# A change to a kernel

A Trainium2 kernel in Tile. Each change is traced through the code before it is run; then its result is given, and at the end why.

## The inputs

The reference program's inputs, by name, type and shape:

~~~text
x: float32 [8, 1024, 512]
cond_1024: float32 [8, 512]
L0_cond_base_layer: float32 [512, 512]
L0_cond_w1: float32 [512, 512]
L0_cond_b1: float32 [512]
L0_cond_w2: float32 [512, 8192]
L0_cond_b2: float32 [8192]
L0_cond_ln_g: float32 [512]
L0_cond_ln_b: float32 [512]
L1_cond_weight: float32 [512, 512]
~~~

## The kernel

This version passes the check below.

~~~python
from contextlib import ExitStack
import concourse.bass as bass
import concourse.tile as tile
from concourse import mybir
from concourse._compat import with_exitstack
F32 = mybir.dt.float32
F32R = mybir.dt.float32r
AF = mybir.ActivationFunctionType
ALU = mybir.AluOpType
AX = mybir.AxisListType
PSUM = bass.MemoryType.PSUM
P = 128
NB = 8
NT = 1024
D = 512
KC = D // P
HT = 512
NHALF = NT // HT
HD = D // 2
LN_EPS = 1e-5
D_EPS = 1e-8
SCALE = float(1.0 / D ** 0.5)
NFILL = 4
WARM = 12
@with_exitstack
def cond_resid_kernel(ctx: ExitStack, tc: tile.TileContext, small, cond, condrows, consts,
                      weight, w1, baseT, base, b2rows, w2, x, out):
    nc = tc.nc
    def mm(*args, **kw):
        tc.keep_in_program_order(nc.tensor.matmul(*args, **kw))
    def turn(*args):
        tc.keep_in_program_order(nc.tensor.transpose(*args))
    pin = tc.keep_in_program_order
    class InOrder:
        on = True
        def __init__(self, engine):
            self.engine = engine
        def __getattr__(self, op):
            f = getattr(self.engine, op)
            return lambda *a, **kw: pin(f(*a, **kw)) if InOrder.on else f(*a, **kw)
    ve, se, sy = InOrder(nc.vector), InOrder(nc.scalar), InOrder(nc.sync)
    ppool = ctx.enter_context(tc.tile_pool(name="ppool", bufs=2))
    big = ctx.enter_context(tc.tile_pool(name="big", bufs=9))
    dram = ctx.enter_context(tc.tile_pool(name="dram", bufs=1, space=bass.MemoryType.DRAM))
    acc = ctx.enter_context(tc.tile_pool(name="acc", bufs=4, space=PSUM))
    making = ctx.enter_context(ExitStack())
    cp = making.enter_context(tc.tile_pool(name="cp", bufs=1))
    npool = making.enter_context(tc.tile_pool(name="npool", bufs=2))
    setup = ctx.enter_context(ExitStack())
    misc = setup.enter_context(tc.tile_pool(name="misc", bufs=2, space=PSUM))
    xps = setup.enter_context(tc.tile_pool(name="xps", bufs=1, space=PSUM))
    sp = setup.enter_context(tc.tile_pool(name="sp", bufs=1))
    def big_tile(name, dtype=F32):
        return big.tile([P, KC, D], dtype, tag="big", name=name)
    w_sb = cp.tile([P, KC, D], F32, name="w_sb")
    b_raw = big_tile("b_raw")
    sm = cp.tile([P, 44 + P], F32, name="sm")
    scr = big_tile("scr")
    cnd, ae, xab, drow = scr[:NB, 0, :], scr[:NB, 1, :], scr[:, 2, :], scr[:, 3, :]
    sy.dma_start(sm, small)
    sy.dma_start(cnd, cond)
    for at in (slice(0, 2), slice(2, 4)):
        sy.dma_start(w_sb[:, at, :], weight[:, at, :])
        sy.dma_start(b_raw[:, at, :], baseT[:, at, :])
    w1_sb = big_tile("w1_sb")
    sy.dma_start(w1_sb, w1)
    cst = cp.tile([P, consts.shape[1]], F32, name="cst")
    lng, lnb, b1 = sm[:, 0:4], sm[:, 4:8], sm[:, 8:12]
    condT = sm[:, 12:44].rearrange("p (k b) -> p k b", b=NB)
    ident = sm[:, 44:44 + P]
    neg_a, neg_t, neg_d, neg_u, upper = (cst[:, 2 * P + i:2 * P + i + 1] for i in range(5))
    onehot = cst[:, 2 * P + 5:2 * P + 5 + 2]
    mask = cst[:, 2 * P + 5 + NB:2 * P + 5 + NB + 4]
    zero = sp.tile([P, P], mybir.dt.bfloat16, name="zero")
    ve.memset(zero, 0.0)
    warm = misc.tile([P, D], F32, tag="misc", name="warm")
    def keep_warm(count):
        for _ in range(count):
            mm(warm.rearrange("p (a c) -> p a c", c=P), zero,
               zero.unsqueeze(1).to_broadcast([P, D // P, P]), start=True, stop=True)
    keep_warm(WARM)
    eps_d = cp.tile([P, 1], F32, name="eps_d")
    ve.memset(eps_d, D_EPS)
    eps_l = cp.tile([NB, 1], F32, name="eps_l")
    ve.memset(eps_l, LN_EPS)
    root = cp.tile([NB, 1], F32, name="root")
    se.activation(root, eps_l, AF.Sqrt)
    hT = sp.tile([P, KC, 2, 32], F32, name="hT")
    nc.gpsimd.memset(hT, 0.0)
    bh = cp.tile([P, KC, D], F32R, name="bh")
    bl = cp.tile([P, KC, D], F32R, name="bl")
    wsq = big_tile("wsq")
    ysT = cp.tile([P, KC, NB], F32, name="ysT")
    ysq = sp.tile([P, KC, 4, NB], F32, name="ysq")
    def right_tiles(name):
        h = npool.tile([P, 2, D], F32R, tag="nh", name=f"nh_{name}")
        l = npool.tile([P, 2, D], F32R, tag="nl", name=f"nl_{name}")
        return h, l
    right0 = [right_tiles(f"0_{j}") for j in range(2)]
    n0 = [tuple(t[:, k % 2, :] for t in right0[k // 2]) for k in range(KC)]
    def round_yw(k):
        se.mul(n0[k][0], w_sb[:, k, :], ysT[:, k, 0:1])
    def rest_yw(k):
        h, l = n0[k]
        ve.scalar_tensor_tensor(l, w_sb[:, k, :], ysT[:, k, 0:1], h.bitcast(F32),
                                           ALU.mult, ALU.subtract)
    def twice_i(k):
        blk = b_raw[:, k, k * P:(k + 1) * P]
        ve.scalar_tensor_tensor(blk, ident, 2.0, blk, ALU.mult, ALU.add)
    def round_b(k, lo=0, hi=D, by=se.copy):
        (by(bh[:, k, lo:hi], b_raw[:, k, lo:hi]))
    def rest_b(k):
        ve.tensor_sub(bl[:, k, :], b_raw[:, k, :], bh[:, k, :].bitcast(F32))
    def square_w(k):
        se.activation(wsq[:, k, :], w_sb[:, k, :], AF.Square)
    def newton_rsqrt(v, sd, shape, name):
        r = sp.tile(shape, F32, name=f"r_{name}")
        ve.reciprocal(r, sd)
        t = sp.tile(shape, F32, name=f"t_{name}")
        ve.tensor_mul(t, r, r)
        ve.tensor_mul(t, t, v)
        ve.tensor_scalar(t, t, -0.5, 1.5, ALU.mult, ALU.add)
        return r, t
    ve.tensor_scalar_mul(ysT, condT, SCALE)
    st = sp.tile([NB, 6], F32, name="st")
    ve.bn_stats(st, cnd)
    mv = sp.tile([NB, 2], F32, name="mv")
    ve.bn_aggr(mv, st)
    sd = sp.tile([NB, 1], F32, name="sd")
    se.activation(sd, mv[:, 1:2], AF.Sqrt, bias=eps_l)
    round_yw(0)
    ve_l = sp.tile([NB, 1], F32, name="ve_l")
    ve.tensor_scalar(ve_l, mv[:, 1:2], 1.0, LN_EPS, ALU.mult, ALU.add)
    r, t = newton_rsqrt(ve_l, sd, [NB, 1], "l")
    rstd = sp.tile([NB, 1], F32, name="rstd")
    ve.tensor_mul(rstd, r, t)
    ve.tensor_scalar(ae, cnd, mv[:, 0:1], rstd, ALU.subtract, ALU.mult)
    round_yw(1)
    twice_i(0)
    round_b(0, 0, P, ve.tensor_copy)
    round_b(0, P, D)
    twice_i(1)
    round_b(1)
    rest_yw(0)
    rest_b(0)
    rest_yw(1)
    rest_b(1)
    for k in range(KC):
        square_w(k)
    ysr = ysT.unsqueeze(2).to_broadcast([P, KC, 4, NB])
    ve.tensor_mul(ysq, ysr, ysr)
    def base_mms(ps, c, k, nhl, last):
        h, l = nhl
        for i, (s, m) in enumerate(((bh, h), (bh, l), (bl, h))):
            mm(ps, s[:, k, c * P:(c + 1) * P], m, start=(k == 0 and i == 0),
               stop=(last and k == KC - 1 and i == 2))
    pg = [acc.tile([P, D], F32, tag="acc", name=f"pg_{c}") for c in range(KC)]
    def first_base(k, cs=range(KC)):
        for c in cs:
            base_mms(pg[c], c, k, n0[k], True)
    q = {0: big_tile("q_0")}
    def keep_first(cs):
        for c in cs:
            se.copy(q[0][:, c, :], pg[c])
    def tmp_tile(name, shape=(P, D), dtype=F32):
        t = npool.tile([P, 2, D], dtype, tag="n", name=name, bufs=4)
        return t[:, 0, :]
    class RowsProduct:
        def __init__(self, lhsT, rhs, name):
            self.pq = misc.tile([P, D], F32, tag="misc", name=f"pq_{name}")
            for j in range(KC):
                mm(self.pq[32 * j:32 * j + 32, :], lhsT[:, j].rearrange("p m b -> p (m b)"),
                   rhs[:, j, :], start=True, stop=True)
            self.name = name
        def keep(self):
            self.q = tmp_tile(f"q_{self.name}")
            se.copy(self.q, self.pq)
        def turn(self):
            self.pt = misc.tile([P, KC, P], F32, tag="misc", name=f"pt_{self.name}")
            for o in range(KC):
                turn(self.pt[:, o, :], self.q[:, o * P:(o + 1) * P], ident)
        def sums(self):
            s = sp.tile([P, KC, NB], F32, name=f"s_{self.name}")
            for o in range(KC):
                ve.tensor_reduce(
                    s[:, o, :], self.pt[:, o, :].rearrange("p (j m b) -> p m b j", j=KC, m=4)[:, 0],
                    AX.X, ALU.add)
            return s
    pa = misc.tile([P, KC, NB], F32, tag="misc", name="pa")
    for k in range(KC):
        turn(pa[:, k, :], ae[:, k * P:(k + 1) * P], ident[:NB, :NB])
    keep_warm(5)
    for i, (s, m) in enumerate(((bh, n0[0][0]), (bh, n0[0][1]), (bl, n0[0][0]))):
        for c in range(KC):
            mm(pg[c], s[:, 0, c * P:(c + 1) * P], m, start=(i == 0), stop=False)
    aeT = sp.tile([P, KC, 4, NB], F32, name="aeT")
    ve.tensor_mul(aeT, pa.unsqueeze(2).to_broadcast([P, KC, 4, NB]),
                  lng.unsqueeze(2).unsqueeze(3).to_broadcast([P, KC, 4, NB]))
    ve.tensor_add(aeT, aeT, lnb.unsqueeze(2).unsqueeze(3).to_broadcast([P, KC, 4, NB]))
    round_yw(2)
    twice_i(2)
    round_b(2)
    twice_i(3)
    round_yw(3)
    rest_yw(2)
    rest_b(2)
    first_base(1, (0, 1))
    rv = RowsProduct(ysq, wsq, "v")
    rv.keep()
    round_b(3)
    first_base(1, (2, 3))
    rv.turn()
    rest_yw(3)
    rz = RowsProduct(aeT, w1_sb, "z")
    v = rv.sums()
    sv = sp.tile([P, KC, NB], F32, name="sv")
    se.activation(sv, v, AF.Sqrt, bias=eps_d)
    rz.keep()
    se.activation(root, root, AF.Gelu)
    ve.tensor_scalar(v, v, 1.0, D_EPS, ALU.mult, ALU.add)
    r, t = newton_rsqrt(v, sv, [P, KC, NB], "d")
    dT = tmp_tile("dT").rearrange("p (k m b) -> p k m b", k=KC, m=16)
    ve.tensor_mul(dT, r.unsqueeze(2).to_broadcast([P, KC, 16, NB]),
                  t.unsqueeze(2).to_broadcast([P, KC, 16, NB]))
    rest_b(3)
    first_base(2, (0, 1))
    rz.turn()
    z = rz.sums()
    ve.tensor_add(z, z, b1.unsqueeze(2).to_broadcast([P, KC, NB]))
    for r in range(2):
        se.activation(
            hT[:, :, r, :].rearrange("p k (u m b) -> p k u m b", u=2, m=2)[:, :, :, r],
            z.unsqueeze(2).to_broadcast([P, KC, 2, NB]), AF.Gelu)
    first_base(2, (2,))
    pdr = misc.tile([P, D], F32, tag="misc", name="pdr")
    for o in range(KC):
        turn(pdr[:, o * P:(o + 1) * P], dT[:, o].rearrange("p m b -> p (m b)"), ident)
    work = ppool.tile([P, KC, D], F32R, tag="pl", name="work")
    turns = [0]
    def work_tile():
        turns[0] += 1
        return work[:, turns[0] % KC, :]
    dh = work_tile()
    se.copy(dh, pdr)
    ve.tensor_copy(drow, pdr)
    d_out = dram.tile([NB, D], F32, name="d_out")
    nc.gpsimd.dma_start(d_out, drow[:NB, :])
    dst = sp.tile([P, D], F32R, name="dst")
    sel = sp.tile([P, 2, P], F32R, name="sel")
    onesb = sp.tile([P, 2, P], F32R, name="onesb")
    d_all = {}
    def bcast_d(b):
        pd = misc.tile([P, D], F32, tag="misc", name=f"pd_{b}")
        mm(pd, onesb[:, b, :], dst, start=True, stop=True)
        d_all[b] = pd
    def load_d(b):
        t = npool.tile([P, 2, D], F32, tag="d", name=f"d_{b}", bufs=1)
        for i in range(2):
            d_all[b + i] = t[:, i, :]
            nc.gpsimd.dma_start(t[:, i, :], d_out[b + i:b + i + 1, :].to_broadcast([P, D]))
    def n_half(b, j):
        n = npool.tile([P, 2, D], F32, tag="n", name=f"n_{b}_{j}", bufs=4)
        for kk in range(2):
            k = 2 * j + kk
            ve.scalar_tensor_tensor(n[:, kk, :], w_sb[:, k, :], ysT[:, k, b:b + 1],
                                           d_all[b], ALU.mult, ALU.mult)
        blk = n.rearrange("p k (c i) -> p (k c) i", i=P)[:, 2 * j:2 * j + 6:5, :]
        ve.tensor_add(blk, blk, ident.unsqueeze(1).to_broadcast([P, 2, P]))
        return n
    def round_right(n, name, wide=True):
        h, l = right_tiles(name)
        ats = (slice(0, 2),) if wide else (0, 1)
        for at in ats:
            se.copy(h[:, at, :], n[:, at, :])
        def rest():
            for at in ats:
                ve.tensor_sub(l[:, at, :], n[:, at, :], h[:, at, :].bitcast(F32))
            return h, l
        return rest
    def split_right(n, name):
        return round_right(n, name)()
    left = {1: (bh[:, 0:2, 0:HD], bl[:, 0:2, 0:HD]),
            2: (bh[:, 2:4, 0:HD], bl[:, 2:4, 0:HD]),
            4: (bh[:, 2:4, HD:D], bl[:, 2:4, HD:D])}
    sraw = {}
    a11, a21 = b_raw[:, 0:2, 0:HD], b_raw[:, 0:2, HD:D]
    a12, a22 = b_raw[:, 2:4, 0:HD], b_raw[:, 2:4, HD:D]
    def left_raw(i):
        if i == 5:
            sraw["s"] = big_tile("sraw").rearrange("p k (u i) -> p k u i", u=2)
        s1, s2, s3, s4 = (sraw["s"][:, u] for u in range(4))
        s, x, y, op = {5: (s1, a21, a22, ve.tensor_add), 6: (s2, s1, a11, ve.tensor_sub),
                       3: (s4, a12, s2, ve.tensor_sub), 7: (s3, a11, a21, ve.tensor_sub)}[i]
        op(s, x, y)
        h = cp.tile([P, 2, HD], F32R, name=f"sh_{i}")
        se.copy(h, s)
        sraw[i] = s, h
    def left_rest(i):
        s, h = sraw[i]
        l = cp.tile([P, 2, HD], F32R, name=f"sl_{i}")
        ve.tensor_sub(l, s, h.bitcast(F32))
        left[i] = h, l
    px = [xps.tile([P, D], F32, name=f"px_{h}") for h in range(2)]
    todo = [(h, r, k) for h in (1, 0) for r in range(2) for k in range(KC)]
    rows = ppool.tile([P, KC, D], F32, tag="ph", name="rows")
    crow, b2r = rows[:, 0, :], rows[:, 1:3, :]
    def w2_group():
        h, r, k = todo.pop(0)
        t = big_tile(f"w2_{h}_{r}_{k}")
        sy.dma_start(t, w2[h, r, k])
        if len(todo) == 15:
            sy.dma_start(cst, consts)
        if len(todo) == 8:
            sy.dma_start(crow, condrows)
            sy.dma_start(b2r, b2rows)
        for j in range(4):
            mm(px[h][32 * j:32 * j + 32, :], hT[:, k, r, :], t[:, j, :],
               start=(r == 0 and k == 0), stop=(r == 1 and k == KC - 1))
    def with_bias(h):
        ve.tensor_add(xab, px[h], b2r[:, h, :])
        return xab
    def split(src):
        hi, s = work_tile(), work_tile()
        se.copy(hi, src)
        ve.scalar_tensor_tensor(s, hi.bitcast(F32), neg_u, src, ALU.mult, ALU.add)
        return s
    kept = {}
    def stack(srcs, neg, name, g):
        ps = misc.tile([P, D], F32, tag="misc", name=f"ps_{name}{g}")
        for i, src in enumerate(srcs):
            mm(ps, sel[:, g, :], src, start=(i == 0), stop=(i == len(srcs) - 1))
        hi = work_tile()
        se.copy(hi, ps)
        def rest():
            s = sp.tile([P, D], F32R, name=f"st_{name}{g}")
            ve.scalar_tensor_tensor(s, hi.bitcast(F32), neg, ps, ALU.mult, ALU.add)
            kept[name, g] = dram.tile([P, D], F32R, name=f"kept_{name}{g}")
            nc.gpsimd.dma_start(kept[name, g], s)
            return s
        return rest
    def rank_t():
        xb = with_bias(1)
        by = tmp_tile("by")
        ve.scalar_tensor_tensor(by, crow, SCALE, xb, ALU.mult, ALU.mult)
        hi, s = work_tile(), work_tile()
        se.copy(hi, by)
        yield
        ve.scalar_tensor_tensor(s, hi.bitcast(F32), neg_u, by, ALU.mult, ALU.add)
        by = s.bitcast(F32)
        yield
        pb = misc.tile([P, KC, P], F32, tag="misc", name="pb")
        for k in range(KC):
            turn(pb[:, k, :], by[:, k * P:(k + 1) * P], ident)
        byT = work_tile().rearrange("p (k c) -> p k c", k=KC)
        se.copy(byT, pb)
        yield
        pt = misc.tile([P, D], F32, tag="misc", name="pt_t")
        for k in range(KC):
            for i, w in enumerate((wh, wl)):
                mm(pt, byT[:, k, :], w[:, k, :], start=(k == 0 and i == 0),
                   stop=(k == KC - 1 and i == 1))
        t = tmp_tile("t")
        ve.tensor_mul(t, pt, drow)
        ve.scalar_tensor_tensor(t, xb, upper, t, ALU.mult, ALU.add)
        th, tl = work_tile(), work_tile()
        se.copy(th, t)
        yield
        ve.tensor_sub(tl, t, th.bitcast(F32))
        yield
        for g in range(2):
            done = stack((th, tl), neg_t, "t", g)
            yield
            stt[g] = done()
            yield
    def times_d(b, c):
        ve.tensor_mul(q[b][:, c, :], q[b][:, c, :], d_all[b])
    def add_base():
        blk = q[0].rearrange("p k (c i) -> p (k c) i", i=P)[:, 0:16:5, :]
        ve.scalar_tensor_tensor(blk, ident.unsqueeze(1).to_broadcast([P, KC, P]), 2.0, blk,
                                ALU.mult, ALU.add)
        nc.gpsimd.dma_start(q[0], base, accum_op=ALU.add)
    def round_w(k):
        se.copy(wh[:, k, :], w_sb[:, k, :])
    def rest_w(k):
        ve.tensor_sub(wl[:, k, :], w_sb[:, k, :], wh[:, k, :].bitcast(F32))
    tm = {}
    def mask_t():
        tm[0] = sp.tile([P, D], F32R, name="tm_0")
        ve.tensor_scalar_mul(tm[0], stt[0].bitcast(F32), mask[:, 0:1])
    def rank_first(c):
        ps = misc.tile([P, D], F32, tag="misc", name=f"pr_0_{c}")
        mm(ps, sa[0][:, c * P:(c + 1) * P], tm[0], start=True, stop=True)
        ve.tensor_add(q[0][:, c, :], ps, q[0][:, c, :])
    fold = {}
    def load_rank(b):
        for name in ("a", "t"):
            g, i = divmod(b, 4)
            fold[name, b] = npool.tile([P, D], F32R, tag=f"f{name}", name=f"f{name}_{b}", bufs=2)
            for c in range(KC):
                nc.gpsimd.dma_start(fold[name, b][32 * c:32 * c + 32, :],
                                    kept[name, g][32 * i:32 * i + 32, :])
    def rank_term(b):
        ps = [acc.tile([P, D], F32, tag="acc", name=f"pr_{b}_{c}") for c in range(KC)]
        for c in range(KC):
            at = slice(32 * c, 32 * c + 32)
            mm(ps[c], fold["a", b][at, c * P:(c + 1) * P], fold["t", b][at, :],
               start=True, stop=True)
        for c in range(KC):
            ve.tensor_add(q[b][:, c, :], ps[c], q[b][:, c, :])
    class Base:
        def __init__(self, b):
            self.b, self.n, self.at, self.ps = b, [], 0, {}
        def add(self, hl):
            self.n += [(hl[0][:, kk, :], hl[1][:, kk, :]) for kk in range(2)]
        def units(self, count):
            if not self.at:
                q[self.b] = big_tile(f"q_{self.b}")
            for _ in range(count):
                j, c, kk = self.at // 8, self.at // 2 % KC, self.at % 2
                k = 2 * j + kk
                if k == 0:
                    self.ps[c] = acc.tile([P, D], F32, tag="acc", name=f"pq_{self.b}_{c}")
                base_mms(self.ps[c], c, k, self.n[k], True)
                if k == KC - 1:
                    se.copy(q[self.b][:, c, :], self.ps[c])
                self.at += 1
    class Pair:
        ORDER = (1, 2, 5, 6, 3, 7, 4)
        def __init__(self, b):
            self.b = b
            self.todo = [(p, s) for p in self.ORDER for s in range(2)]
            self.n, self.rest, self.right, self.bank = {}, {}, {}, {}
        def sums(self, p):
            n, b = self.n, self.b
            if p == 1:
                return n["t"]
            if p == 2:
                return n["21"]
            if p == 3:
                return n["22"]
            if p == 5:
                r, a, c = n["t"], n["12"], n["t"]
            elif p == 6:
                r, a, c = n["t"], n["22"], n["t"]
            elif p == 7:
                r, a, c = n["12"], n["22"], n["12"]
            else:
                r, a, c = n["21"], n["21"], n["t"]
            ve.tensor_sub(r, a, c)
            return r
        def make_n(self, p):
            if p in (1, 2, 5, 6):
                key, i, j = {1: ("t", 0, 0), 2: ("21", 0, 1), 5: ("12", 1, 0), 6: ("22", 1, 1)}[p]
                self.n[key] = n_half(self.b + i, j)
        def round(self, p):
            self.rest[p] = round_right(self.sums(p), f"{self.b}_p{p}")
        def finish(self, p):
            self.right[p] = self.rest[p]()
        def early(self, p):
            InOrder.on = True
            self.make_n(p)
            InOrder.on = False
        def prepare(self, p):
            self.round(p)
            self.finish(p)
        def product(self, p, s, bank, first):
            (lh, ll), (rh, rl) = left[p], self.right[p]
            at = slice(s * P, (s + 1) * P)
            for kk in range(2):
                for i, (a, m) in enumerate(((lh, rh), (lh, rl), (ll, rh))):
                    mm(bank, a[:, kk, at], m[:, kk, :], start=(first and kk == 0 and i == 0),
                       stop=(kk == 1 and i == 2), skip_group_check=not first)
        def unit(self):
            p, s = self.todo.pop(0)
            b, w, z = self.b, ("w", s), ("z", s)
            key = w if p in (1, 6, 7, 4) else z
            first = p in (1, 5, 2)
            if first:
                self.bank[key] = acc.tile([P, D], F32, tag="acc", name=f"pp_{b}_{p}_{s}")
            if (p, s) in ((1, 0), (6, 0)):
                i = b + (p == 6)
                q[i] = big_tile(f"q_{i}")
            bank = self.bank[key]
            self.product(p, s, bank, first)
            c11, c21 = q[b][:, s, :], q[b][:, 2 + s, :]
            c12, c22 = (q[b + 1][:, s, :], q[b + 1][:, 2 + s, :]) if b + 1 in q else (None, None)
            if p == 1:
                se.copy(c11, bank)
            elif p == 5:
                se.copy(c21, bank)
            elif p == 6:
                se.copy(c12, bank)
            elif p == 3:
                ve.tensor_add(c12, bank, c12)
            elif p == 7:
                se.copy(c22, bank)
                ve.tensor_add(c22, c22, c21)
            elif p == 2:
                ve.tensor_add(c11, bank, c11)
            else:
                se.copy(c21, bank)
        def units(self, count):
            for _ in range(count):
                self.unit()
    ph, pl = {}, {}
    def p_tiles(b):
        ph[b] = ppool.tile([P, KC, D], F32R, tag="ph", name=f"ph_{b}")
        pl[b] = ppool.tile([P, KC, D], F32R, tag="pl", name=f"pl_{b}")
    def split_p(b, j, part=None):
        at = slice(2 * j, 2 * j + 2)
        if part != 1:
            se.copy(ph[b][:, at, :], q[b][:, at, :])
        if part != 0:
            ve.tensor_sub(pl[b][:, at, :], q[b][:, at, :], ph[b][:, at, :].bitcast(F32))
    xs = {}
    raw = {}
    def load_x(b, h):
        raw[b, h] = big_tile(f"x_{b}_{h}")
        sy.dma_start(raw[b, h], x[b, h])
    def split_x(b, j, part=None):
        t = raw[b, j // 2][:, :, (j % 2) * 2 * P:(j % 2 + 1) * 2 * P]
        if part != 1:
            xs[b, j] = big.tile([P, 2, KC, 2 * P], F32R, tag="big", name=f"xs_{b}_{j}")
            se.copy(xs[b, j][:, 0], t)
        if part != 0:
            hi, lo = xs[b, j][:, 0], xs[b, j][:, 1]
            if b == 0 and j:
                se.mul(lo, hi.bitcast(F32), -1.0)
                nc.gpsimd.dma_start(lo, x[b, j // 2][:, :, (j % 2) * 2 * P:(j % 2 + 1) * 2 * P],
                                    accum_op=ALU.add)
            else:
                ve.tensor_sub(lo, t, hi.bitcast(F32))
    stt, sa = [None, None], [None, None]
    wh = ppool.tile([P, KC, D], F32R, tag="ph", name="wh")
    wl = ppool.tile([P, KC, D], F32R, tag="pl", name="wl")
    for k in range(2):
        round_w(k)
    rest_w(0)
    first_base(2, (3,))
    w2_group()
    nc.gpsimd.tensor_copy(onesb, onehot.unsqueeze(2).to_broadcast([P, 2, P]))
    nc.gpsimd.tensor_copy(sel, cst[:, 0:2 * P].rearrange("p (g c) -> p g c", g=2))
    ve.scalar_tensor_tensor(dst, dh.bitcast(F32), neg_d, drow, ALU.mult, ALU.add)
    rest_w(1)
    load_d(2)
    first_base(3, (0,))
    bcast_d(1)
    bcast_d(0)
    first_base(3, (1, 2, 3))
    base1, n1 = Base(1), {}
    def round1(j):
        n1[j] = round_right(n1[j], f"1_{j}", False)
    n1[0] = n_half(1, 0)
    round1(0)
    n1[1] = n_half(1, 1)
    keep_first((0, 1))
    round1(1)
    keep_first((2, 3))
    base1.add(n1[0]())
    for c in range(2):
        times_d(0, c)
    base1.add(n1[1]())
    for c in range(2, KC):
        times_d(0, c)
    w2_group()
    w2_group()
    for k in range(2, KC):
        round_w(k)
    base1.units(4)
    for k in range(2, KC):
        rest_w(k)
    two = Pair(2)
    two.make_n(1)
    w2_group()
    w2_group()
    base1.units(4)
    two.round(1)
    two.make_n(2)
    two.finish(1)
    left_raw(5)
    left_raw(6)
    w2_group()
    w2_group()
    base1.units(6)
    two.round(2)
    left_rest(5)
    left_raw(7)
    left_raw(3)
    w2_group()
    steps = rank_t()
    next(steps)
    left_rest(6)
    w2_group()
    next(steps)
    left_rest(7)
    base1.units(2)
    two.finish(2)
    two.unit()
    left_rest(3)
    w2_group()
    next(steps)
    two.make_n(5)
    two.round(5)
    w2_group()
    two.unit()
    next(steps)
    add_base()
    two.finish(5)
    next(steps)
    two.units(2)
    w2_group()
    next(steps)
    w2_group()
    next(steps)
    mask_t()
    two.unit()
    two.make_n(6)
    next(steps)
    two.round(6)
    w2_group()
    w2_group()
    next(steps)
    two.unit()
    two.finish(6)
    w2_group()
    load_x(0, 0)
    xa = (split(with_bias(0)),)
    two.round(3)
    two.units(2)
    done = stack(xa, neg_a, "a", 0)
    sa[0] = done()
    two.finish(3)
    two.round(7)
    two.unit()
    p_tiles(0)
    rank_first(0)
    rank_first(1)
    two.unit()
    split_p(0, 0, 0)
    rank_first(2)
    rank_first(3)
    split_p(0, 0, 1)
    split_p(0, 1)
    two.finish(7)
    split_x(0, 0)
    two.units(2)
    two.round(4)
    sa[1] = stack(xa, neg_a, "a", 1)()
    two.finish(4)
    split_x(0, 1)
    two.units(2)
    InOrder.on = False
    setup.close()
    po = ctx.enter_context(tc.tile_pool(name="po", bufs=4, space=PSUM))
    pools = {"o": making.enter_context(tc.tile_pool(name="opool", bufs=4))}
    def main(b, t):
        s = xs[b, t // 2]
        at = slice((t % 2) * P, (t % 2 + 1) * P)
        ps = po.tile([P, D], F32, tag="po", name=f"po_{b}_{t}")
        for c in range(KC):
            for i, (u, m) in enumerate(((0, ph[b]), (0, pl[b]), (1, ph[b]))):
                mm(ps, s[:, u, c, at], m[:, c, :],
                   start=(c == 0 and i == 0), stop=(c == KC - 1 and i == 2))
        o = pools["o"].tile([P, D], F32, tag="o", name=f"o_{b}_{t}")
        se.copy(o, ps)
        nc.scalar.dma_start(out[b, t * P:(t + 1) * P, :], o)
    class Seven:
        ORDER = (1, 5, 6, 2, 7, 3, 4)
        def __init__(self, b):
            self.b, self.left = b, {}
        def make_sums(self):
            b, late = self.b, pools["late"]
            t = late.tile([P, 4, 2, HD], F32R, tag="tl", name=f"tl_{b}", bufs=2)
            h = late.tile([P, 4, 2, HD], F32R, tag="th", name=f"th_{b}", bufs=2)
            raws = late.tile([P, 4, 2, HD], F32, tag="sums", name=f"traw_{b}", bufs=1)
            t1, t2, t3, t4 = (raws[:, i] for i in range(4))
            b11, b12 = q[b][:, 0:2, 0:HD], q[b][:, 0:2, HD:D]
            b21, b22 = q[b][:, 2:4, 0:HD], q[b][:, 2:4, HD:D]
            for o, x, y in ((t1, b12, b11), (t2, b22, t1), (t3, b22, b12), (t4, b21, t2)):
                ve.tensor_sub(o, x, y)
            for i in range(0, 4, 2):
                at = slice(i, i + 2)
                se.copy(h[:, at], raws[:, at])
                ve.tensor_sub(t[:, at], raws[:, at], h[:, at].bitcast(F32))
            self.right = {5: (h[:, 0], t[:, 0]), 6: (h[:, 1], t[:, 1]), 7: (h[:, 2], t[:, 2]),
                          4: (h[:, 3], t[:, 3])}
        def make_right(self):
            b = self.b
            p_tiles(b)
            for rows, cols in ((slice(0, 4), slice(0, HD)), (slice(2, 4), slice(HD, D))):
                se.copy(ph[b][:, rows, cols], q[b][:, rows, cols])
                ve.tensor_sub(pl[b][:, rows, cols], q[b][:, rows, cols],
                              ph[b][:, rows, cols].bitcast(F32))
            for p, rows, cols in ((1, slice(0, 2), slice(0, HD)), (2, slice(2, 4), slice(0, HD)),
                                  (3, slice(2, 4), slice(HD, D))):
                self.right[p] = ph[b][:, rows, cols], pl[b][:, rows, cols]
        def make_left(self, g):
            b, late = self.b, pools["late"]
            top, low = (raw[b, g][:, :, 2 * P * i:2 * P * (i + 1)] for i in range(2))
            a11, a12, a21, a22 = top[:, 0:2], top[:, 2:4], low[:, 0:2], low[:, 2:4]
            s = late.tile([P, 4, 2, 2 * P], F32R, tag="sl", name=f"sl_{b}_{g}", bufs=2)
            h = late.tile([P, 4, 2, 2 * P], F32R, tag="sh", name=f"sh_{b}_{g}", bufs=2)
            x = late.tile([P, 2, 2, 2 * P], F32R, tag="x22", name=f"x22_{b}_{g}", bufs=2)
            xa = big.tile([P, 2, KC, 2 * P], F32R, tag="big", name=f"xa_{b}_{g}")
            raws = late.tile([P, 4, 2, 2 * P], F32, tag="sums", name=f"sraw_{b}_{g}", bufs=1)
            s1, s2, s3, s4 = (raws[:, i] for i in range(4))
            self.left[g] = {5: (h[:, 0], s[:, 0]), 6: (h[:, 1], s[:, 1]), 7: (h[:, 2], s[:, 2]),
                            3: (h[:, 3], s[:, 3]), 4: (x[:, 0], x[:, 1]),
                            1: (xa[:, 0, 0:2], xa[:, 1, 0:2]), 2: (xa[:, 0, 2:4], xa[:, 1, 2:4])}
            def rest(two):
                ve.tensor_sub(s[:, two], raws[:, two], h[:, two].bitcast(F32))
            se.copy(xa[:, 0], top)
            se.copy(x[:, 0], a22)
            ve.tensor_add(s1, a21, a22)
            ve.tensor_sub(s2, s1, a11)
            yield
            se.copy(h[:, 0:2], raws[:, 0:2])
            ve.tensor_sub(s3, a11, a21)
            ve.tensor_sub(s4, a12, s2)
            yield
            se.copy(h[:, 2:4], raws[:, 2:4])
            ve.tensor_sub(xa[:, 1], top, xa[:, 0].bitcast(F32))
            yield
            rest(slice(0, 2))
            yield
            ve.tensor_sub(x[:, 1], a22, x[:, 0].bitcast(F32))
            yield
            rest(slice(2, 4))
            yield
        def product(self, g, p, banks, first):
            (lh, ll), (rh, rl) = self.left[g][p], self.right[p]
            for m in range(2):
                bank, at = (banks[0], m) if len(banks) == 1 else (banks[m], 0)
                for kk in range(2):
                    for i, (a, r) in enumerate(((lh, rh), (lh, rl), (ll, rh))):
                        mm(bank[:, at, :], a[:, kk, m * P:(m + 1) * P], r[:, kk, :],
                           start=(first and at == 0 and kk == 0 and i == 0),
                           stop=(kk == 1 and i == 2), skip_group_check=True)
        def part(self, g, steps=(), last=False):
            b, bank, steps = self.b, {}, iter(steps)
            o1, o2 = (pools["late"].tile([P, 2, D], F32, tag="o2", name=f"o{i}_{b}_{g}", bufs=3)
                      for i in range(2))
            for p in self.ORDER:
                key = {5: "z", 3: "z", 2: "v"}.get(p, "w")
                first = p in (1, 5, 2)
                if first:
                    pool, tag = (po, "po") if key == "z" else (acc, "acc")
                    bank[key] = [pool.tile([P, 2, HD], F32, tag=tag, name=f"s{key}{i}_{b}_{g}")
                                 for i in range(2 if key == "w" and last else 1)]
                self.product(g, p, bank[key], first)
                o, cols = {1: (o1, slice(0, HD)), 2: (o1, slice(0, HD)), 3: (o1, slice(HD, D)),
                           6: (o1, slice(HD, D)), 4: (o2, slice(0, HD)), 5: (o2, slice(HD, D)),
                           7: (o2, slice(HD, D))}[p]
                for m, u in enumerate(bank[key]):
                    u, to = (u, slice(0, 2)) if len(bank[key]) == 1 else (u[:, 0:1], slice(m, m + 1))
                    if p in (2, 3, 7):
                        ve.tensor_add(o[:, to, cols], u, o[:, to, cols])
                    else:
                        se.copy(o[:, to, cols], u)
                    if last and p in (2, 3, 7, 4):
                        self.store(se if p == 4 else sy, o, g, int(p in (4, 7)), to, cols)
                    elif p in (3, 4):
                        self.store(se, o, g, int(p == 4), to, slice(0, D))
                next(steps, None)
        def store(self, queue, o, g, half, ms, cols):
            at = g * HT + 2 * P * half
            queue.dma_start(
                out[self.b, at + P * ms.start:at + P * ms.stop, cols].rearrange("(m p) d -> p m d", p=P),
                o[:, ms, cols])
    def late_pools():
        making.close()
        pools["o"] = ctx.enter_context(tc.tile_pool(name="opool2", bufs=4))
        pools["late"] = ctx.enter_context(tc.tile_pool(name="late", bufs=1))
    NTT = NT // P
    after = {}
    def at(b, t, f, *args):
        after.setdefault((b, t), []).append((f, args))
    def new_pair(b):
        pairs[b] = Pair(b)
    pairs = {}
    place = lambda i: divmod(i, NTT)
    for b in range(1, 4):
        first = (b - 1) * NTT
        at(*place(max(0, 3 * b - 7)), load_rank, b)
        at(*place(3 * b - 1), rank_term, b)
        for j in range(2):
            at(*place(first + 3 + j), split_p, b, j)
    for b, spots in ((4, [11 + 3 * n // 4 for n in range(14)]), (6, [24 + 2 * n // 3 for n in range(14)])):
        first, end = spots[0], spots[-1] + 1
        at(*place(first - 9), load_d, b)
        at(*place(first - 6), new_pair, b)
        for n, p in enumerate(Pair.ORDER):
            spot = spots[2 * n]
            at(*place(spot - 5), lambda b=b, p=p: pairs[b].early(p))
            at(*place(spot - 2), lambda b=b, p=p: pairs[b].prepare(p))
        for spot in spots:
            at(*place(spot), lambda b=b: pairs[b].unit())
        at(*place(first + 2), load_rank, b)
        at(*place(first + 4), load_rank, b + 1)
        at(*place(end), rank_term, b)
        at(*place(end + 1), rank_term, b + 1)
    for b, spot in ((4, 27), (5, 33)):
        for j in range(2):
            at(*place(spot + j), split_p, b, j)
    sevens = [Seven(NB - 2), Seven(NB - 1)]
    def all_left(i, g):
        for _ in sevens[i].make_left(g):
            pass
    at(*place(36), late_pools)
    at(*place(38), sevens[0].make_sums)
    at(*place(41), sevens[0].make_right)
    at(*place(42), load_x, NB - 2, 0)
    at(*place(42), sevens[1].make_sums)
    at(*place(43), all_left, 0, 0)
    at(*place(46), load_x, NB - 2, 1)
    TILES = (NB - 2) * NTT
    for i in range(TILES):
        b, t = divmod(i, NTT)
        if t == 0 and i + NTT < TILES:
            p_tiles(b + 1)
        main(b, t)
        if t % 4 == 0 and i + 4 < TILES:
            load_x(*divmod(i // 4 + 1, NHALF))
        if t % 2 == 0 and i + 4 < TILES:
            split_x(*divmod(i // 2 + 2, NTT // 2))
        for f, args in after.get((b, t), ()):
            f(*args)
    InOrder.on = True
    load_x(NB - 1, 0)
    sevens[0].part(0, sevens[0].make_left(1))
    load_x(NB - 1, 1)
    sevens[1].make_right()
    sevens[0].part(1, sevens[1].make_left(0))
    sevens[1].part(0, sevens[1].make_left(1))
    sevens[1].part(1, last=True)
def kernel(**inputs):
    import numpy as np
    import concourse.bacc as bacc
    import concourse.tile as tile_
    from concourse.bass_utils import run_bass_kernel_spmd as run
    a = {k: np.asarray(v) for k, v in inputs.items()}
    f32 = np.float32
    def chunks(m):
        return np.ascontiguousarray(m.reshape(KC, P, -1).transpose(1, 0, 2))
    def cols(v):
        return v.reshape(KC, P).T
    cond = a["cond_1024"]
    small = np.concatenate(
        [cols(a["L0_cond_ln_g"]), cols(a["L0_cond_ln_b"]), cols(a["L0_cond_b1"]),
         cond.reshape(NB, KC, P).transpose(2, 1, 0).reshape(P, KC * NB),
         np.eye(P, dtype=f32)], axis=1)
    b2 = a["L0_cond_b2"].reshape(2, D, 4, 2)
    b2rows = np.zeros((4, 4, NB, 2, D), f32)
    b2rows[:, :2] = b2rows[:, 2:] = b2.transpose(2, 3, 0, 1)[:, :, None]
    b2rows = b2rows.reshape(P, 2, D)
    row = np.arange(P)
    rb, rm, rj = row % 8, (row // 8) % 4, row // 32
    rank = 2 * rj + rm % 2
    col = np.arange(P)
    ci, cs, cr = col // 32, (col // 8) % 4, col % 8
    consts = np.zeros((P, 2 * P + 5 + NB + 4), f32)
    for g in range(2):
        consts[:, g * P:(1 + g) * P] = ((rank[:, None] == cr[None])
                                        & (rb[:, None] == 4 * g + ci[None]))
    consts[:, 2 * P] = np.where(cs % 2 == 1, -1.0, 0.0)
    consts[:, 2 * P + 1] = np.where(cs >= 2, -1.0, 0.0)
    consts[:, 2 * P + 2] = np.where(row // 8 == 1, -1.0, 0.0)
    consts[:, 2 * P + 3] = np.where(rm >= 2, -1.0, 0.0)
    consts[:, 2 * P + 4] = rm < 2
    consts[:, 2 * P + 5:2 * P + 5 + NB] = (row[:, None] < 16) & (rb[:, None] == np.arange(NB)[None])
    consts[:, 2 * P + 5 + NB:] = row[:, None] // 32 == np.arange(4)[None]
    arrays = {
        "small": np.ascontiguousarray(small),
        "cond": np.ascontiguousarray(cond),
        "condrows": np.ascontiguousarray(np.broadcast_to(cond, (16, NB, D)).reshape(P, D)),
        "consts": consts,
        "weight": chunks(a["L1_cond_weight"]),
        "w1": chunks(a["L0_cond_w1"]),
        "baseT": chunks(a["L0_cond_base_layer"].T),
        "base": chunks(a["L0_cond_base_layer"]),
        "b2rows": b2rows,
        "w2": np.ascontiguousarray(
            a["L0_cond_w2"].reshape(KC, P, 2, D, 4, 2).transpose(2, 5, 0, 1, 4, 3)),
        "x": np.ascontiguousarray(
            a["x"].reshape(NB, NHALF, HT, KC, P).transpose(0, 1, 4, 3, 2)),
    }
    nc = bacc.Bacc("TRN2", target_bir_lowering=False, num_devices=1)
    args = [nc.dram_tensor(f"in_{n}", v.shape, mybir.dt.from_np(v.dtype), kind="ExternalInput").ap()
            for n, v in arrays.items()]
    o = nc.dram_tensor("out", (NB, NT, D), F32, kind="ExternalOutput").ap()
    with tile_.TileContext(nc) as tc:
        cond_resid_kernel(tc, *args, o)
    r = run(nc, [{f"in_{n}": v for n, v in arrays.items()}], core_ids=[0])
    return r.results[0]["out"]
~~~

## The check

Each version is built for the chip and then run in the instruction-level simulator with its race detector on. The run must end, and the outputs must be finite and agree with the reference within bounds. A version can fail by a data race, a semaphore race, a deadlock, NaN or inf, wrong values, a read of memory that it has not written, or a refusal by the build. The simulator fills memory that was never written with NaN and refuses most reads of bytes that still belong to an earlier tile. Tile gives a tile its slot at its first write; tiles of one tag take their slots in the order in which the code first writes them, while other ready work may be reordered; a deadlock over slots is found when the kernel is built.

## Change 1, to the kernel above

~~~diff
--- before.py
+++ after.py
@@ -93,8 +93,8 @@
     ysT = cp.tile([P, KC, NB], F32, name="ysT")
     ysq = sp.tile([P, KC, 4, NB], F32, name="ysq")
     def right_tiles(name):
-        h = npool.tile([P, 2, D], F32R, tag="nh", name=f"nh_{name}")
-        l = npool.tile([P, 2, D], F32R, tag="nl", name=f"nl_{name}")
+        h = npool.tile([P, 2, D], F32R, tag="nh", name=f"nh_{name}", bufs=3)
+        l = npool.tile([P, 2, D], F32R, tag="nl", name=f"nl_{name}", bufs=3)
         return h, l
     right0 = [right_tiles(f"0_{j}") for j in range(2)]
     n0 = [tuple(t[:, k % 2, :] for t in right0[k // 2]) for k in range(KC)]
@@ -387,26 +387,40 @@
     def mask_t():
         tm[0] = sp.tile([P, D], F32R, name="tm_0")
         ve.tensor_scalar_mul(tm[0], stt[0].bitcast(F32), mask[:, 0:1])
-    def rank_first(c):
-        ps = misc.tile([P, D], F32, tag="misc", name=f"pr_0_{c}")
-        mm(ps, sa[0][:, c * P:(c + 1) * P], tm[0], start=True, stop=True)
-        ve.tensor_add(q[0][:, c, :], ps, q[0][:, c, :])
-    fold = {}
+    def seed(b, c, ps):
+        se.copy(ps, q[b][:, c, :])
+    def take(b, c, ps):
+        se.copy(ph[b][:, c, :], ps)
+        ve.tensor_sub(pl[b][:, c, :], ps, ph[b][:, c, :].bitcast(F32))
+    def onto(ps, a, t):
+        mm(ps, a, t, start=False, stop=True, skip_group_check=True)
+    def rank_first(c, ps):
+        onto(ps, sa[0][:, c * P:(c + 1) * P], tm[0])
+    fold, pools = {}, {}
     def load_rank(b):
         for name in ("a", "t"):
             g, i = divmod(b, 4)
-            fold[name, b] = npool.tile([P, D], F32R, tag=f"f{name}", name=f"f{name}_{b}", bufs=2)
+            fold[name, b] = pools["fold"].tile([P, D], F32R, tag=f"f{name}", name=f"f{name}_{b}", bufs=2)
             for c in range(KC):
                 nc.gpsimd.dma_start(fold[name, b][32 * c:32 * c + 32, :],
                                     kept[name, g][32 * i:32 * i + 32, :])
-    def rank_term(b):
+    def rank_term(b, take_p=False):
         ps = [acc.tile([P, D], F32, tag="acc", name=f"pr_{b}_{c}") for c in range(KC)]
+        if take_p:
+            for c in range(KC):
+                seed(b, c, ps[c])
         for c in range(KC):
             at = slice(32 * c, 32 * c + 32)
-            mm(ps[c], fold["a", b][at, c * P:(c + 1) * P], fold["t", b][at, :],
-               start=True, stop=True)
+            a, t = fold["a", b][at, c * P:(c + 1) * P], fold["t", b][at, :]
+            if take_p:
+                onto(ps[c], a, t)
+            else:
+                mm(ps[c], a, t, start=True, stop=True)
         for c in range(KC):
-            ve.tensor_add(q[b][:, c, :], ps[c], q[b][:, c, :])
+            if take_p:
+                take(b, c, ps[c])
+            else:
+                ve.tensor_add(q[b][:, c, :], ps[c], q[b][:, c, :])
     class Base:
         def __init__(self, b):
             self.b, self.n, self.at, self.ps = b, [], 0, {}
@@ -470,7 +484,7 @@
                 for i, (a, m) in enumerate(((lh, rh), (lh, rl), (ll, rh))):
                     mm(bank, a[:, kk, at], m[:, kk, :], start=(first and kk == 0 and i == 0),
                        stop=(kk == 1 and i == 2), skip_group_check=not first)
-        def unit(self):
+        def unit(self, hold=None):
             p, s = self.todo.pop(0)
             b, w, z = self.b, ("w", s), ("z", s)
             key = w if p in (1, 6, 7, 4) else z
@@ -490,11 +504,16 @@
                 se.copy(c21, bank)
             elif p == 6:
                 se.copy(c12, bank)
+            elif p == 3 and hold is not None:
+                hold.append(lambda: ve.tensor_add(c12, bank, c12))
             elif p == 3:
                 ve.tensor_add(c12, bank, c12)
             elif p == 7:
                 se.copy(c22, bank)
-                ve.tensor_add(c22, c22, c21)
+                if hold is not None:
+                    hold.append(lambda: ve.tensor_add(c22, c22, c21))
+                else:
+                    ve.tensor_add(c22, c22, c21)
             elif p == 2:
                 ve.tensor_add(c11, bank, c11)
             else:
@@ -576,83 +595,90 @@
     base1.units(4)
     two.round(1)
     two.make_n(2)
+    two.round(2)
+    left_raw(5)
     two.finish(1)
-    left_raw(5)
     left_raw(6)
-    w2_group()
-    w2_group()
-    base1.units(6)
-    two.round(2)
     left_rest(5)
     left_raw(7)
     left_raw(3)
+    left_rest(6)
+    add_base()
+    w2_group()
+    w2_group()
+    base1.units(6)
     w2_group()
     steps = rank_t()
     next(steps)
-    left_rest(6)
+    left_rest(7)
     w2_group()
     next(steps)
-    left_rest(7)
     base1.units(2)
+    left_rest(3)
     two.finish(2)
     two.unit()
-    left_rest(3)
+    two.make_n(5)
     w2_group()
     next(steps)
-    two.make_n(5)
     two.round(5)
+    two.finish(5)
     w2_group()
     two.unit()
     next(steps)
-    add_base()
-    two.finish(5)
     next(steps)
+    two.make_n(6)
     two.units(2)
     w2_group()
     next(steps)
+    two.round(6)
     w2_group()
     next(steps)
     mask_t()
     two.unit()
-    two.make_n(6)
+    two.finish(6)
     next(steps)
-    two.round(6)
-    w2_group()
-    w2_group()
+    w2_group()
+    w2_group()
+    two.round(3)
     next(steps)
+    bank = [px[1], misc.tile([P, D], F32, tag="misc", name="pr_0_1")]
+    p_tiles(0)
+    for c in range(2):
+        seed(0, c, bank[c])
     two.unit()
-    two.finish(6)
+    two.finish(3)
     w2_group()
     load_x(0, 0)
     xa = (split(with_bias(0)),)
-    two.round(3)
     two.units(2)
     done = stack(xa, neg_a, "a", 0)
+    bank.append(px[0])
+    seed(0, 2, bank[2])
+    two.round(7)
     sa[0] = done()
-    two.finish(3)
-    two.round(7)
-    two.unit()
-    p_tiles(0)
-    rank_first(0)
-    rank_first(1)
-    two.unit()
-    split_p(0, 0, 0)
-    rank_first(2)
-    rank_first(3)
-    split_p(0, 0, 1)
-    split_p(0, 1)
+    bank.append(misc.tile([P, D], F32, tag="misc", name="pr_0_3"))
+    seed(0, 3, bank[3])
     two.finish(7)
+    held = []
+    two.unit(held)
+    for c in range(KC):
+        rank_first(c, bank[c])
+        take(0, c, bank[c])
     split_x(0, 0)
-    two.units(2)
+    two.unit(held)
+    two.unit(held)
+    two.unit(held)
+    sa[1] = stack(xa, neg_a, "a", 1)()
     two.round(4)
-    sa[1] = stack(xa, neg_a, "a", 1)()
     two.finish(4)
+    for f in held:
+        f()
     split_x(0, 1)
-    two.units(2)
     InOrder.on = False
     setup.close()
     po = ctx.enter_context(tc.tile_pool(name="po", bufs=4, space=PSUM))
-    pools = {"o": making.enter_context(tc.tile_pool(name="opool", bufs=4))}
+    pools["fold"] = making.enter_context(tc.tile_pool(name="folds", bufs=2))
+    pools["o"] = making.enter_context(tc.tile_pool(name="opool", bufs=4))
     def main(b, t):
         s = xs[b, t // 2]
         at = slice((t % 2) * P, (t % 2 + 1) * P)
@@ -779,12 +805,13 @@
         pairs[b] = Pair(b)
     pairs = {}
     place = lambda i: divmod(i, NTT)
-    for b in range(1, 4):
-        first = (b - 1) * NTT
-        at(*place(max(0, 3 * b - 7)), load_rank, b)
-        at(*place(3 * b - 1), rank_term, b)
-        for j in range(2):
-            at(*place(first + 3 + j), split_p, b, j)
+    at(*place(1), two.unit)
+    at(*place(2), two.unit)
+    for b, load, spot in ((1, 0, 3), (3, 1, 6), (2, 4, 9)):
+        at(*place(load), load_rank, b)
+        at(*place(spot), rank_term, b, b < 3)
+    for j in range(2):
+        at(*place(19 + j), split_p, 3, j)
     for b, spots in ((4, [11 + 3 * n // 4 for n in range(14)]), (6, [24 + 2 * n // 3 for n in range(14)])):
         first, end = spots[0], spots[-1] + 1
         at(*place(first - 9), load_d, b)
~~~

### Trace

1. Hunks in order.
- `right_tiles`: tags `nh` and `nl` go from 2 to 3 slots.
- `seed`, `take`, `onto` are new. `rank_first` takes a bank and accumulates with `start=False`. The fold tiles leave `npool` for `pools["fold"]`. `rank_term` gains `take_p`.
- `unit(hold)`: the additions of products 3 and 7 can be deferred.
- Setup sequence: rounds, `left_*`, `add_base` and `make_n` move. `px[1]`, `px[0]` and two `misc` tiles become the rank banks of batch 0, and `split_p(0, ..)` goes.
- A `folds` pool opens after `setup.close()`.
- Main schedule: two units of product 4 move to places 1 and 2, and `rank_term` runs for 1, 3, 2 at places 3, 6, 9.

2. Space. `npool` gains 2 tags × one 4096-byte slot = 8192 and loses `fa`, `ft` at 2 × 2 × 2048 = 8192, so the setup phase is unchanged. After `setup.close()`, `folds` 8192 plus `opool` 8192 = 16384 replace `sp`. `sp` holds: `zero` 256, `hT` 1024, `ysq` 512, `aeT` 512, five 128-byte tiles 640, `dst` 2048, `sel` 1024, `onesb` 1024, four `st_` tiles 8192, `tm_0` 2048, in all 17280 without the tiny ones. 16384 fits where 17280 did.

3. Do the deferred counts still agree? `w2_group` calls: 1, then 2 (3), 2 (5), 2 (7), 1 (8), then `steps = rank_t()`. The first eight groups are `h = 1`, so `px[1]` is whole before `with_bias(1)`. Later: 9, 10, 11, 12, 13, two more (15), and the 16th just before `load_x(0, 0)` and `with_bias(0)`. `rank_t` yields nine times. `next(steps)` also occurs nine times, and the seventh sets `stt[0]` just before `mask_t()`.

4. Accumulation onto a ScalarE seed is the central suspicion. `onto` uses `start=False` after `se.copy(ps, q...)`. The Trainium skill's PSUM page says ScalarE writes do not alter `has_written`; such a matmul adds only where an earlier matmul left the bit set, else it overwrites the seed. Each bank therefore needs its last TensorE history.
- `px[1]`, `px[0]`: `w2_group` writes each 32-partition quadrant over all 512 columns, with start only at `r == 0 and k == 0`. All bits are set.
- `misc` has two slots. The order is `pb` (transposes), `pt_t`, `ps_t0`, `ps_t1`, `pr_0_1`, `ps_a0`, `pr_0_3`, `ps_a1`. `pb` could leave only its last 128 columns marked, if each transpose starts afresh. But `ps_t0` and `ps_t1` both write [128, 512] after it with a `start` matmul, and so does `ps_a0`. Whichever slot `pr_0_1` or `pr_0_3` gets, all bits are set.
- `acc` at place 3: the last users are the four banks of `Pair(2)`, whose products stream `m[:, kk, :]`, 512 columns over 128 partitions. At place 9 the last user is `rank_term(3)` with `start=True`, again full width. Bits are set everywhere, so the seed is added to.

5. Reuse of the `px` banks. `seed(0, 0, px[1])` follows `with_bias(1)` in the first `next(steps)`; `px[0]` is seeded after `split(with_bias(0))`. Each read precedes the overwrite in code, and Tile orders accesses to one tile. ScalarE may write fp32 to PSUM. In `take` VectorE has one PSUM input and one SBUF input, which is legal.

6. Slots of `misc`: can a first write wait on a later release? `pr_0_1` needs `ps_t0` freed, by the seventh step. `ps_a0` needs `ps_t1`, freed by the ninth. `seed(0, 3, ..)` comes after `sa[0] = done()`, which frees `ps_a0`. `ps_a1` comes after all four `take` calls. No wait points forward.

7. Slots of `nh`/`nl` by three: order 0_0, 0_1, 1_0, 1_1, p1, p2, p5, p6, p3, p7, p4. `two.round(2)` needs 1_0, whose eight units are done by the second `base1.units(4)`. `round(5)` needs 1_1: 4+4+6+2 = 16 units precede it. `round(6)` needs p1's two units, both earlier; `round(3)` needs p2's; `round(7)` needs p5's; `round(4)` needs p6's. All precede, so moving `round(2)` ahead of `base1.units(6)` is covered by the third slot.

8. Slots of `n` (four): `t`, `21`, `by`, `12`, temporary `t`, `22`. `make_n(5)` now precedes the third step; `by` was last read in the second step, so the temporary takes its slot in the fourth. `make_n(6)` follows the fifth step, where `tl` last reads the temporary. This closes on the two `next(steps)` before `two.make_n(6)`.

9. In-place sums. `round(5)` overwrites `n["t"]` after `finish(1)`; `round(6)` after `finish(5)`; `round(7)` overwrites `n["12"]`, which no pending rest reads; `round(4)` reads `t` and rewrites `21` after `finish(6)` and `finish(2)`. Values stay as intended.

10. Deferred additions. Units run (1,0),(1,1),(2,·),(5,0),(5,1),(6,·),(3,0),(3,1),(7,·), then (4,·) at places 1 and 2. Each lambda captures its own call's `c12`, `bank`, `c22`, `c21`. Could product 4's `se.copy(c21, bank)` destroy the `c21` that product 7 needs? The loop `for f in held: f()` comes before it. The z banks stay allocated; no `acc` tile is requested before place 3.

11. Batch 0 and `ph`, `pl`. `add_base()` follows all `times_d(0, c)` and precedes the seeds, whose reads of `q[0]` depend on the accumulating DMA. `ph_0` and `pl_0` first need writing in `take`, after `wh` and `wl` were last read in the fourth step.

12. Main loop. `p_tiles(1)` runs at place 0, `take` at 3, use at 8. `p_tiles(2)` runs at 8, `take` at 9 once `ph_0` ends with tile 7, use at 16. `p_tiles(3)` runs at 16, `split_p(3)` at 19 and 20, use at 24. Folds: 1 and 3 occupy the two slots; load 2 at place 4 follows `rank_term(1)` at 3. `q[2]` is final after place 2, before 9. For tag `big`, `q_3`, `x_0_0` and `xs` keep their order, and `q_0` is still freed before `split_x(0, 0)`.

13. Weighing. The riskiest new access is the matmul with `start=False` onto a ScalarE seed; the full-width `mm(ps, sel[:, g, :], src, start=(i == 0), ...)` and the 512-column products close it by leaving every bit set. The slot orders in steps 6 to 8 point backwards and the space fits. What remains is an unseen slot cycle or builder check in the unpinned main loop. The forecast is a pass.

Verdict before the run: it passes the check (chance of passing: 82 in 100).

### Result

The version passed the check.

## Why change 1 passed

A near version deadlocked:

~~~text
DeadlockException: Deadlock detected!
Tile d_4_865 (needed by I-866, InstDMACopy from kernel.py::260) is waiting for a slot of tag 'd' of pool 'npool' (bufs=1); all of that tag's slots are held by d_2_305.
Tile n_3_1_564 (needed by I-565, InstTensorScalarPtr from kernel.py::40) is waiting for a slot of tag 'n' of pool 'npool' (bufs=4); all of that tag's slots are held by n_2_0_383, n_2_1_416, n_3_0_516, t_560.
If the tiles on a line above must be live at the same time, raise bufs= for their tag or give some of them another tag.
  line 918, in kernel: with tile_.TileContext(nc) as tc:
~~~

From that version to this one:

~~~diff
--- before.py
+++ after.py
@@ -626,6 +626,6 @@
     two.unit()
     next(steps)
+    next(steps)
     two.make_n(6)
-    next(steps)
     two.units(2)
     w2_group()
~~~

The tight place is tag `n` of `npool`, with `bufs=4`. When `two.make_n(6)` first writes `n_3_1`, the tiles `n_2_0`, `n_2_1` and `n_3_0` are still needed by the later sums for products 6, 7 and 4. The only slot that can come free is that of `t` from `rank_t`.

`t` is last read by `ve.tensor_sub(tl, t, th.bitcast(F32))`, which runs in the fifth `next(steps)`. This version issues the fourth and fifth steps back to back before `two.make_n(6)`, so that read comes first.

The near version put `two.make_n(6)` before the fifth step. The VectorE work is pinned there (`InOrder.on = True`), so the read that frees `t` stood behind the write that needed its slot. The message names exactly this: `n_3_1_564` waits, and the slots are held by `n_2_0_383, n_2_1_416, n_3_0_516, t_560`. The line on `d_4_865` follows from it, since `n_3_1` still has to read `d_2_305`.

The passing kernel ran `two.make_n(6)` only after the seventh step. The rule, that a tile gets its slot at its first write and tiles of one tag are written in code order, is the check's; the holders come from the message.

The trace in hindsight. The forecast was right. Step 8 decided it: it lists the `n` tiles in order and closes on "the two `next(steps)` before `two.make_n(6)`", the very line the near version lacked. Recounted: nine yields and nine `next(steps)`, sixteen `w2_group` calls, sixteen `base1` units, fourteen units of `Pair(2)`, and 17280 bytes in `sp` all agree. Step 13 ranked the matmuls onto a seeded bank as riskiest; no run of a version that breaks there is shown. The pass settles its open doubt about an unseen slot cycle or builder check in the main loop; the chip is not run.

To carry over. When a preparation that first writes a tile of a full tag is moved earlier among the steps of a generator, list the tag's live tiles at that point and check that the pinned last read of the one to be freed is issued before the new tile's first write.
